# A change to a kernel

A Trainium2 kernel in Tile for eight cores. Each change is traced through the code before it is run; then its result is given, and at the end why.

## The inputs

From the reference program:

~~~python
kernel_name = 'mk_seq_postln_d1_jaxref_r8_83b021'
~~~

The reference program's inputs, by name, type and shape, before any split over the cores:

~~~text
L0_attn_embeddings: bfloat16 [8, 512, 128]
L0_attn_W_Q: bfloat16 [128, 128]
L0_attn_W_K: bfloat16 [128, 128]
L0_attn_W_V: bfloat16 [128, 128]
L0_ffn_gate_w: bfloat16 [128, 8]
L0_ffn_gate_b: bfloat16 [8]
L0_ffn_w1: bfloat16 [8, 128, 512]
L0_ffn_b1: bfloat16 [8, 512]
L0_ffn_w2: bfloat16 [8, 512, 128]
L0_ffn_b2: bfloat16 [8, 128]
L0_ffn_ln_g: bfloat16 [128]
L0_ffn_ln_b: bfloat16 [128]
~~~

## The kernel

This version passes the check below.

~~~python
import concourse.bass as bass
import concourse.tile as tile
from concourse import mybir
from concourse.libnrt import (
    PhysicalAddress,
    get_dma_mask_from_physical,
    logical_to_physical_core_id,
)
F32 = mybir.dt.float32
BF16 = mybir.dt.bfloat16
ALU = mybir.AluOpType
ACT = mybir.ActivationFunctionType
AX = mybir.AxisListType
ET = mybir.EngineType
NEG = -1.0e30
EPS = 1e-5
TEMP = 0.9
def input_shard_spec():
    return {"L0_attn_embeddings": (("core_a", "core_b", "hbm"), None, None)}
def _bcast(ap, parts):
    a = ap.unsqueeze(0)
    return a.broadcast_to([parts, *a.shape[1:]])
def kernel(tc, ins, outs):
    nc = tc.nc
    V, S, T, G = nc.vector, nc.scalar, nc.tensor, nc.gpsimd
    emb = ins["L0_attn_embeddings"]
    out = outs[0]
    scale = 1.0 / float(128.0) ** 0.5
    with (
        tc.sbuf_pool(name="const", bufs=1) as cp,
        tc.sbuf_pool(name="work", bufs=4) as wk,
        tc.sbuf_pool(name="hid", bufs=6) as hp,
        tc.psum_pool(name="ps", bufs=1) as ps,
    ):
        uid = [0]
        def bank(n):
            uid[0] += 1
            return ps.tile([128, 512], F32, name=f"b{uid[0]}", offset=2048 * n)
        def bankh(n):
            uid[0] += 1
            return ps.tile([128, 1024], BF16, name=f"b{uid[0]}", offset=2048 * n)
        def big(n):
            uid[0] += 1
            return ps.tile([128, 2, 512], F32, name=f"b{uid[0]}", offset=4096 * n)
        x_sb = cp.tile([128, 4, 128], BF16, name="x_sb")
        wq = cp.tile([128, 128], BF16, name="wq")
        wk_ = cp.tile([128, 128], BF16, name="wk")
        wva = cp.tile([128, 144], BF16, name="wva")
        gw = cp.tile([128, 8], BF16, name="gw")
        gb = cp.tile([128, 8], BF16, name="gb")
        w1 = cp.tile([128, 8, 512], BF16, name="w1")
        w1p = cp.tile([128, 8, 512], BF16, name="w1p")
        w2 = cp.tile([128, 8, 4, 128], BF16, name="w2")
        b2 = cp.tile([128, 2, 128], BF16, name="b2")
        lng = cp.tile([128, 128], BF16, name="lng")
        lnb = cp.tile([128, 128], BF16, name="lnb")
        w1d = ins["L0_ffn_w1"]
        w2d = ins["L0_ffn_w2"]
        def pairs(ap):
            return ap[256:512].rearrange("(i q t) d -> t q i d", i=2, t=2)
        def load_w1(es):
            nc.sync.dma_start(out=w1[:, es], in_=w1d[es].rearrange("e d f -> d e f"))
        def load_w2(es):
            nc.sync.dma_start(out=w2[:, es], in_=w2d[es].rearrange("e (p q) d -> p e q d", q=4))
        S.preload_act_table_set("natural_log_exp_and_others")
        V.memset(b2[:], 0.0)
        x_pr = cp.tile([128, 2, 2, 128], BF16, name="x_pr")
        nc.sync.dma_start(out=x_pr[:], in_=emb[0].rearrange("(a p c) d -> p a c d", a=2, c=2))
        nc.sync.dma_start(out=wq[:], in_=ins["L0_attn_W_Q"][:, :])
        nc.sync.dma_start(out=wk_[:], in_=ins["L0_attn_W_K"][:, :])
        nc.sync.dma_start(out=wva[:, 0:128], in_=ins["L0_attn_W_V"][:, :])
        nc.sync.dma_start(out=gw[:], in_=ins["L0_ffn_gate_w"][:, :])
        nc.sync.dma_start(out=x_sb[:, 0:2], in_=emb[0, 0:256].rearrange("(c p) d -> p c d", p=128))
        load_w1(slice(0, 1))
        row = cp.tile([128, 8, 512], BF16, name="row")
        def load_row(es):
            nc.sync.dma_start(out=row[:, es], in_=_bcast(w1d[es, 127, :], 128))
        load_row(slice(0, 2))
        load_w1(slice(1, 2))
        nc.sync.dma_start(out=gb[:], in_=_bcast(ins["L0_ffn_gate_b"][:], 128))
        nc.sync.dma_start(out=w1p[127:128].rearrange("o e f -> o (e f)"),
                          in_=ins["L0_ffn_b1"][:, :].rearrange("e f -> (e f)").unsqueeze(0))
        load_row(slice(2, 4))
        load_w1(slice(2, 4))
        for t in range(2):
            nc.sync.dma_start(out=x_sb[64 * t:64 * t + 64, 2:4], in_=pairs(emb[0])[t])
        load_w2(slice(0, 2))
        load_row(slice(4, 6))
        load_w1(slice(4, 6))
        load_w2(slice(2, 4))
        load_row(slice(6, 8))
        load_w1(slice(6, 8))
        load_w2(slice(4, 8))
        for k in range(2):
            nc.sync.dma_start(out=b2[8 * k:8 * k + 8, k], in_=ins["L0_ffn_b2"][:, :])
        nc.sync.dma_start(out=lnb[:], in_=_bcast(ins["L0_ffn_ln_b"][:], 128))
        nc.sync.dma_start(out=lng[:], in_=_bcast(ins["L0_ffn_ln_g"][:], 128))
        gath = [cp.tile([64, 7, 2, 128] if c > 1 else [128, 7, 128], BF16, name=f"gath{c}") for c in range(4)]
        groups = [list(range(8))]
        with (
            tc.collective(replica_groups=groups, shared_outs=[g[:] for g in gath], sems=4) as cc,
            tc.manual_schedule(engines={ET.PE, ET.Activation, ET.DVE, ET.Pool}),
        ):
            recv = cc.sems
            negones = cp.tile([128, 128], BF16, name="negones")
            V.memset(negones[:], -1.0)
            ident = cp.tile([128, 128], BF16, name="ident")
            V.memset(ident[:], 0.0)
            dummy = cp.tile([128, 1], F32, name="dummy")
            V.memset(dummy[:], 0.0)
            G.affine_select(out=ident[:], in_=ident[:], compare_op=ALU.not_equal, fill=1.0,
                            base=0, pattern=[[-1, 128]], channel_multiplier=1)
            wide = negones[:].unsqueeze(1).broadcast_to([128, 2, 128])
            wt = bank(7)
            def warm(k, wt=wt):
                for _ in range(k):
                    T.matmul(wt[:, 0:256].rearrange("p (a b) -> p a b", b=128), negones[:], wide)
            warm(8)
            maskq = cp.tile([128, 128], BF16, name="maskq")
            V.memset(maskq[:], 0.0)
            G.affine_select(out=maskq[:], in_=maskq[:], compare_op=ALU.is_ge, fill=NEG,
                            base=0, pattern=[[-1, 128]], channel_multiplier=1)
            maskp = cp.tile([128, 128], BF16, name="maskp")
            V.memset(maskp[:], 0.0)
            for t in range(2):
                G.affine_select(out=maskp[64 * t:64 * t + 64], in_=maskp[64 * t:64 * t + 64],
                                compare_op=ALU.is_ge, fill=NEG, base=t, pattern=[[-1, 128]], channel_multiplier=2)
            epst = cp.tile([128, 1], F32, name="epst")
            V.memset(epst[:], EPS)
            pbs = cp.tile([128, 2, 128], BF16, name="pbs")
            V.memset(pbs[:], 0.0)
            ones = cp.tile([128, 128], BF16, name="ones")
            V.memset(ones[:], 1.0)
            mhalf = cp.tile([128, 1], F32, name="mhalf")
            V.memset(mhalf[:], -0.5)
            va = cp.tile([128, 4, 137], BF16, name="va")
            V.memset(va[:, :, 136:137], 1.0)
            x1b = cp.tile([128, 4, 128], BF16, name="x1b")
            V.memset(x1b[:, :, 127:128], 1.0)
            tieb = cp.tile([128, 8], F32, name="tieb")
            for e in range(8):
                V.memset(tieb[:, e:e + 1], -1e-6 * e)
            xt = cp.tile([128, 512], BF16, name="xt")
            qt = cp.tile([128, 512], BF16, name="qt")
            kt = cp.tile([128, 512], BF16, name="kt")
            xt_ps = [bankh(0), bankh(1)]
            for a in range(2):
                for b in range(2):
                    T.transpose(xt_ps[a][:, b * 128:(b + 1) * 128], x_pr[:, a, b, :], ident[:])
            for i in range(2):
                S.copy(xt[:, i * 128:(i + 1) * 128].rearrange("d (p c) -> d p c", c=2),
                       xt_ps[0][:, 0:256].rearrange("d (c i p) -> d i p c", c=2, i=2)[:, i])
            V.tensor_copy(xt[:, 256:512].rearrange("d (p c) -> d p c", c=2),
                          xt_ps[1][:, 0:256].rearrange("d (c p) -> d p c", c=2))
            xtp = cp.tile([128, 256], BF16, name="xtp")
            V.tensor_copy(xtp[:].rearrange("d (i t q) -> d i t q", i=2, t=2),
                          xt_ps[1][:, 0:256].rearrange("d (t i q) -> d i t q", t=2, i=2))
            warm(1)
            for i in range(2):
                hs = slice(i * 128, (i + 1) * 128)
                q_ps, k_ps = bank(2 + 2 * i), bank(3 + 2 * i)
                T.matmul(q_ps[:, 0:128], wq[:], xt[:, hs])
                T.matmul(k_ps[:, 0:128], wk_[:], xt[:, hs])
                S.activation(qt[:, hs], q_ps[:, 0:128], ACT.Copy, scale=scale)
                V.tensor_copy(kt[:, hs], k_ps[:, 0:128])
            wvt_ps = bankh(6)
            T.transpose(wvt_ps[:, 0:128], wva[:, 0:128], ident[:])
            wvt = cp.tile([128, 128], BF16, name="wvt")
            S.copy(wvt[:], wvt_ps[:, 0:128])
            G.tensor_copy(wva[:, 136:144], gw[:])
            q2_ps = bank(0)
            T.matmul(q2_ps[:, 0:256], wq[:], xtp[:])
            S.activation(qt[:, 256:512], q2_ps[:, 0:256], ACT.Copy, scale=scale)
            csgb = cp.tile([128, 16], F32, name="csgb")
            def sm():
                sm_ps = bank(6)
                T.matmul(sm_ps[:, 0:8], wvt[:], gw[:])
                T.matmul(sm_ps[:, 8:16], ones[:], gw[:])
                S.copy(wva[:, 128:136], sm_ps[:, 0:8])
                S.copy(csgb[:, 0:8], sm_ps[:, 8:16])
            def k_hi():
                k2_ps = bank(1)
                T.matmul(k2_ps[:, 0:256], wk_[:], xt[:, 256:512])
                V.tensor_copy(kt[:, 256:512], k2_ps[:, 0:256])
            xe = cp.tile([128, 4, 136], F32, name="xe")
            G.tensor_copy(xe[:, 0:2, 0:128], x_sb[:, 0:2])
            sp = [None] * 4
            nm = [wk.tile([128, 1], F32, name="nm") for _ in range(4)]
            pq = [wk.tile([128, 512], BF16, name="pq") for _ in range(4)]
            pt = [wk.tile([128, 512], BF16, name="pt") for _ in range(4)]
            def s_mm(i, n):
                k = (i + 1) * 128
                sp[i] = bank(n)[:, 0:k]
                q = qt[:, i * 128:(i + 1) * 128]
                mask = (maskp if i > 1 else maskq)[:]
                if i == 0:
                    T.matmul(sp[i], ident[:], mask, start=True, stop=False)
                T.matmul(sp[i], q, kt[:, 0:k], start=(i > 0), stop=(i == 0))
                if i:
                    T.matmul(sp[i][:, k - 128:k], ident[:], mask, start=False, stop=True)
                if i == 3:
                    return lambda: V.tensor_reduce(nm[i][:], sp[i], AX.X, ALU.max, negate=True)
                V.tensor_reduce(nm[i][:], sp[i], AX.X, ALU.max, negate=True)
            def exps(i):
                S.activation(pq[i][:, 0:(i + 1) * 128], sp[i], ACT.Exp, bias=nm[i][:])
            def p_t(i, n):
                tp = bankh(n)
                for j in range(i + 1):
                    js = slice(j * 128, (j + 1) * 128)
                    T.transpose(tp[:, js], pq[i][:, js], ident[:])
                return lambda copy: copy(pt[i][:, 0:(i + 1) * 128], tp[:, 0:(i + 1) * 128])
            w1q = w1p[:].rearrange("d e (p q) -> d e q p", q=4)
            s_mm(0, 2)
            k_hi()
            sm()
            s_mm(1, 3)
            exps(0)
            def sub(e, eng=G):
                eng.tensor_tensor(w1p[0:127, e, :], w1[0:127, e, :], row[0:127, e, :], ALU.subtract)
            sub(0)
            def vproj(a):
                v_ps = bank(6 + a)
                for b in range(2):
                    c = 2 * a + b
                    T.matmul(v_ps[:, b * 144:b * 144 + 144], xt[:, c * 128:(c + 1) * 128], wva[:])
                if a:
                    for b in range(2):
                        T.matmul(v_ps[:, 288 + 8 * b:296 + 8 * b], xtp[:, b * 128:(b + 1) * 128], wva[:, 136:144])
                v3 = v_ps[:, 0:288].rearrange("p (b n) -> p b n", b=2)
                yield
                S.copy(va[:, 2 * a:2 * a + 2, 0:136], v3[:, :, 0:136])
                if a == 0:
                    S.copy(xe[:, 0:2, 128:136], v3[:, :, 136:144])
                else:
                    S.copy(xe[:, 2:4, 128:136], v_ps[:, 288:304].rearrange("p (b n) -> p b n", b=2))
                yield
            v0, v1 = vproj(0), vproj(1)
            next(v0), next(v0)
            exps(1)
            cp0 = p_t(0, 0)
            cp0(V.tensor_copy)
            s_mm(2, 4)
            s_tail = s_mm(3, 5)
            y = cp.tile([128, 4, 136], F32, name="y")
            mv = cp.tile([128, 4, 2], F32, name="mv")
            rstd = cp.tile([128, 4], F32, name="rstd")
            x1T = cp.tile([128, 4, 128], BF16, name="x1T")
            logit = cp.tile([128, 4, 8], F32, name="logit")
            m8 = cp.tile([128, 4, 8], F32, name="m8")
            p = cp.tile([128, 4, 8], F32, name="p")
            acc = cp.tile([128, 4, 128], F32, name="acc")
            xb = cp.tile([128, 4, 128], F32, name="xb")
            op = [None] * 4
            def pv(i, n):
                op[i] = bank(n)
                for j in range(i + 1):
                    T.matmul(op[i][:, 0:137], pt[i][:, j * 128:(j + 1) * 128], va[:, j, :],
                             start=(j == 0), stop=(j == i))
            def ln1(i):
                V.scalar_tensor_tensor(y[:, i, :], xe[:, i, :], op[i][:, 136:137], op[i][:, 0:136],
                                       ALU.mult, ALU.add)
                er2 = wk.tile([128, 1], F32, name="er2")
                V.tensor_scalar(er2[:], op[i][:, 136:137], EPS, op[i][:, 136:137], ALU.mult, ALU.mult)
                yield
                bs = wk.tile([128, 6], F32, name="bs")
                V.bn_stats(bs[:], y[:, i, 0:128])
                yield
                V.bn_aggr(mv[:, i, :], bs[:])
                yield
                ve = wk.tile([128, 1], F32, name="ve")
                if i == 0:
                    S.activation(ve[:], mv[:, i, 1:2], ACT.Ln, bias=er2[:])
                    S.activation(rstd[:, i:i + 1], ve[:], ACT.Exp, scale=-0.5)
                else:
                    V.tensor_scalar(ve[:], mv[:, i, 1:2], er2[:], None, ALU.add)
                    G.tensor_tensor(rstd[:, i:i + 1], ve[:], mhalf[:], ALU.pow)
                yield
                V.tensor_scalar(x1b[:, i, 0:127], y[:, i, 0:127], mv[:, i, 0:1], rstd[:, i:i + 1],
                                ALU.subtract, ALU.mult)
                yield
            x1tp = {}
            def x1t_copy(i, copy):
                copy(x1T[:, i, :], x1tp[i][:, 0:128])
            def x1t_mm(i, n, copy):
                x1tp[i] = tp = bankh(n)
                T.transpose(tp[:, 0:128], x1b[:, i, :], ident[:])
                if copy is not None:
                    x1t_copy(i, copy)
            def gate(a, n0, n1):
                t2 = slice(2 * a, 2 * a + 2)
                sh = [128, 2, 8]
                cs = csgb[:, 0:8].unsqueeze(1).broadcast_to(sh)
                gbb = csgb[:, 8:16].unsqueeze(1).broadcast_to(sh)
                lg = logit[:, t2, :]
                V.tensor_tensor(lg, cs, mv[:, t2, 0:1].broadcast_to(sh), ALU.mult)
                yield
                V.tensor_tensor(lg, y[:, t2, 128:136], lg, ALU.subtract)
                yield
                V.tensor_tensor(lg, lg, rstd[:, t2].unsqueeze(2).broadcast_to(sh), ALU.mult)
                yield
                V.tensor_tensor(lg, lg, gbb, ALU.add)
                yield
                for i in (2 * a, 2 * a + 1):
                    V.max(m8[:, i, :], logit[:, i, :])
                yield
                nb = wk.tile([128, 2], F32, name="nb")
                V.tensor_tensor(nb[:], m8[:, t2, 0], m8[:, t2, 1], ALU.add)
                kp = wk.tile(sh, F32, name="kp")
                V.tensor_tensor(kp[:], lg, m8[:, t2, 1:2].broadcast_to(sh), ALU.is_ge)
                yield
                z = wk.tile(sh, F32, name="z")
                V.scalar_tensor_tensor(z[:], lg, 2.0, nb[:].unsqueeze(2).broadcast_to(sh), ALU.mult, ALU.subtract)
                if a:
                    yield
                th = wk.tile(sh, F32, name="th")
                S.activation(th[:], z[:], ACT.Tanh, scale=0.5 / TEMP)
                yield
                V.tensor_scalar(th[:], th[:], 0.5, 0.5, ALU.mult, ALU.add)
                yield
                V.tensor_tensor(p[:, t2, :], kp[:], th[:], ALU.mult)
                pb = pbs[:, a, :]
                V.tensor_tensor(pb[:, 0:16].rearrange("p (a e) -> p a e", a=2), kp[:], th[:], ALU.mult)
                yield
                tp = bankh(n0)
                T.transpose(tp[:, 0:128], pb, ident[:])
                pT = wk.tile([128, 128], BF16, name="pT")
                (V.tensor_copy if a == 0 else S.copy)(pT[:], tp[:, 0:128])
                yield
                bp = bank(n1)
                T.matmul(bp[:, 0:256], pT[:], b2[:].rearrange("k a d -> k (a d)"))
                bpv = bp[:, 0:256].rearrange("p (a d) -> p a d", a=2)
                if a == 0:
                    V.tensor_tensor(acc[:, t2, :], bpv, acc[:, t2, :], ALU.add)
                else:
                    S.copy(acc[:, t2, :], bpv)
                yield
            def resid(i):
                G.tensor_scalar(xb[:, i, :], y[:, i, 0:128], mv[:, i, 0:1], rstd[:, i:i + 1], ALU.subtract, ALU.mult)
                G.tensor_tensor(xb[:, i, :], xb[:, i, :], lnb[:], ALU.add)
            w1q = w1p[:].rearrange("d e (p q) -> d e q p", q=4)
            hps, hsb = {}, {}
            def ffn1(i, a, n, bs=(0, 1)):
                for b in bs:
                    h_ps = bank(2 * n + b)
                    for f in range(4):
                        T.matmul(h_ps[:, f * 128:(f + 1) * 128], w1q[:, 2 * a + b, f, :], x1T[:, i, :])
                    h = hp.tile([128, 512], BF16, name="h")
                    S.activation(h[:], h_ps[:], ACT.Gelu)
                    hsb[i, a, b] = h
            yb = {}
            def ffn2(i, a, n, n2=None):
                y_ps = bank(n)
                yb[i, a] = ys = [y_ps[:, 0:128], y_ps[:, 128:256] if n2 is None else bank(n2)[:, 0:128]]
                for b in range(2):
                    e = 2 * a + b
                    h = hsb[i, a, b]
                    for f in range(4):
                        T.matmul(ys[b], h[:, f * 128:(f + 1) * 128], w2[:, e, f, :],
                                 start=(f == 0), stop=(f == 3))
            acc2 = cp.tile([128, 128], F32, name="acc2")
            zs = [cp.tile([128, 128], F32, name=f"z{k}") for k in range(2)]
            def combine(i, a, g=None):
                for b in range(2):
                    e = 2 * a + b
                    if i == 3 and a > 1 and b:
                        S.activation(zs[a - 2][:], yb[i, a][b], ACT.Copy, scale=p[:, i, e:e + 1])
                        G.tensor_tensor(acc2[:], acc2[:], zs[a - 2][:], ALU.add)
                        continue
                    dst = acc2[:] if i == 3 and b else acc[:, i, :]
                    if (e == 0 and i < 2) or (e == 1 and i == 3):
                        V.tensor_scalar(dst, yb[i, a][b], p[:, i, e:e + 1], None, ALU.mult)
                    else:
                        V.scalar_tensor_tensor(dst, yb[i, a][b], p[:, i, e:e + 1], dst, ALU.mult, ALU.add)
                    if b == 0 and g is not None:
                        go(g)
            def moments(src):
                bs = wk.tile([128, 6], F32, name="bs")
                V.bn_stats(bs[:], src)
                yield
                uid[0] += 1
                mv2 = cp.tile([128, 2], F32, name=f"mv2_{uid[0]}")
                V.bn_aggr(mv2[:], bs[:])
                yield
                return mv2
            def rsqrt(mv2):
                ve = wk.tile([128, 1], F32, name="ve")
                G.tensor_scalar(ve[:], mv2[:, 1:2], EPS, None, ALU.add)
                rs2 = wk.tile([128, 1], F32, name="rs2")
                G.tensor_tensor(rs2[:], ve[:], mhalf[:], ALU.pow)
                return rs2
            def finish(i):
                t = wk.tile([128, 128], F32, name="t")
                u = wk.tile([128, 128], F32, name="u")
                res = wk.tile([128, 128], BF16, name="res")
                if i < 3:
                    mv2 = yield from moments(acc[:, i, :])
                    rs2 = rsqrt(mv2)
                    V.scalar_tensor_tensor(u[:], acc[:, i, :], mv2[:, 0:1], lng[:], ALU.subtract, ALU.mult)
                    yield
                    V.scalar_tensor_tensor(t[:], u[:], rs2[:], xb[:, i, :], ALU.mult, ALU.add)
                    yield
                    mv3 = yield from moments(t[:])
                    rs3 = rsqrt(mv3)
                    yield
                    (V if i == 0 else G).tensor_scalar(res[:], t[:], mv3[:, 0:1], rs3[:], ALU.subtract, ALU.mult)
                else:
                    mv2 = yield from moments(acc[:, i, :])
                    sg = wk.tile([128, 1], F32, name="sg")
                    S.activation(sg[:], mv2[:, 1:2], ACT.Sqrt, bias=epst[:])
                    V.scalar_tensor_tensor(u[:], acc[:, i, :], mv2[:, 0:1], lng[:], ALU.subtract, ALU.mult)
                    e2 = wk.tile([128, 1], F32, name="e2")
                    V.tensor_scalar(e2[:], mv2[:, 1:2], EPS, EPS, ALU.add, ALU.mult)
                    V.scalar_tensor_tensor(t[:], xb[:, i, :], sg[:], u[:], ALU.mult, ALU.add)
                    mv3 = yield from moments(t[:])
                    sg3 = wk.tile([128, 1], F32, name="sg3")
                    S.activation(sg3[:], mv3[:, 1:2], ACT.Sqrt, bias=e2[:])
                    rs3 = wk.tile([128, 1], F32, name="rs3")
                    V.reciprocal(rs3[:], sg3[:])
                    V.tensor_scalar(res[:], t[:], mv3[:, 0:1], rs3[:], ALU.subtract, ALU.mult)
                if i == 1:
                    yield
                ts = slice(i * 128, (i + 1) * 128)
                for arm in tc.SwitchCoreId([ET.Pool, ET.SP], n=256):
                    rank = arm.logical % 8
                    base = arm.logical - rank
                    if rank:
                        dst = logical_to_physical_core_id(base, arm.node_id_4)
                        pa = PhysicalAddress.from_phys(dst, node_id=arm.node_id_4)
                        moves = [(gath[i][:, rank - 1], res[:])]
                        if i > 1:
                            moves = [(gath[i][:, rank - 1, t], res[64 * t:64 * t + 64]) for t in range(2)]
                        for dst_ap, src_ap in moves:
                            cc.remote_dma(
                                dst_ap, src_ap, remote_sem=recv[i], pid=pa.pnc, routing_id=pa.rid,
                                dma_engine_mask=get_dma_mask_from_physical(arm.pa.phys, dst),
                            )
                    else:
                        cc.wait_entry_barrier(synchronizes=[gath[i][:]])
                        if i > 1:
                            nc.sync.dma_start(out=pairs(out[0])[:, :, i - 2], in_=res[:])
                        else:
                            nc.sync.dma_start(out=out[0, ts], in_=res[:])
                        inc = sum(
                            get_dma_mask_from_physical(
                                logical_to_physical_core_id(base + k, arm.node_id_4), arm.pa.phys
                            ).bit_count()
                            for k in range(1, 8)
                        )
                        cc.wait_inc(recv[i], 2 * inc if i > 1 else inc, acquire=[gath[i][:]])
                        if i > 1:
                            nc.sync.dma_start(out=out[1:8, ts].rearrange("r (q t) d -> q r (t d)", t=2),
                                              in_=gath[i][:].rearrange("q r t d -> q r (t d)"))
                        else:
                            nc.sync.dma_start(out=out[1:8, ts].rearrange("r p d -> p r d"), in_=gath[i][:])
                yield
            def run(*gens):
                live = list(gens)
                while live:
                    for g in list(live):
                        if next(g, g) is g:
                            live.remove(g)
            def some(queue, k):
                while queue and k:
                    if next(queue[0], queue) is queue:
                        queue.pop(0)
                    else:
                        k -= 1
            L = [ln1(i) for i in range(4)]
            def go(g, k=1):
                for _ in range(k):
                    next(g, None)
            def once(*fns):
                for f in fns:
                    f()
                yield
            pv(0, 6)
            cp1 = p_t(1, 1)
            go(L[0])
            exps(2)
            cp1(S.copy)
            next(v1)
            go(L[0], 3)
            s_tail()
            go(L[0])
            pv(1, 3)
            cp2 = p_t(2, 4)
            exps(3)
            S.preload_act_table(ACT.Gelu)
            x1t_mm(0, 2, None)
            go(L[1])
            x1t_copy(0, V.tensor_copy)
            go(L[1], 3)
            G.tensor_tensor(csgb[:, 8:16], gb[:], tieb[:], ALU.add)
            G.tensor_copy(xe[:, 2:4, 0:128], x_sb[:, 2:4])
            sub(1, V)
            cp3 = p_t(3, 5)
            ffn1(0, 0, 0)
            next(v1)
            cp2(S.copy)
            pv(2, 6)
            cp3(S.copy)
            g0, g1 = gate(0, 4, 4), gate(1, 4, 4)
            go(L[1])
            x1t_mm(1, 3, None)
            go(g0, 2)
            pv(3, 7)
            go(g0)
            x1t_copy(1, V.tensor_copy)
            sub(2, V)
            ffn1(1, 0, 1)
            for e in range(3, 6):
                sub(e)
            go(g0)
            go(L[2])
            go(g0)
            go(L[3])
            go(g0, 2)
            ffn1(0, 1, 0)
            go(L[2])
            go(L[3])
            go(L[2])
            go(L[3])
            go(L[2])
            go(g0)
            go(L[3])
            ffn2(0, 0, 5)
            go(g1)
            go(g0)
            go(g1)
            combine(0, 0)
            ffn1(1, 1, 1)
            ffn2(1, 0, 6)
            go(L[2])
            combine(1, 0, g1)
            go(g1)
            sub(6)
            ffn1(0, 2, 0)
            ffn2(0, 1, 7)
            go(g0)
            sub(7, V)
            ffn1(1, 2, 1)
            ffn2(1, 1, 5)
            x1t_mm(2, 4, None)
            combine(0, 1, once(lambda: go(L[3]), lambda: x1t_copy(2, V.tensor_copy)))
            go(g1)
            combine(1, 1, g1)
            go(g1)
            ffn1(0, 3, 0)
            go(g1)
            ffn2(0, 2, 6)
            go(g0)
            combine(0, 2, g1)
            ffn1(1, 3, 1)
            ffn2(1, 2, 7)
            x1t_mm(3, 4, V.tensor_copy)
            combine(1, 2, g1)
            for i in range(4):
                resid(i)
            F = [finish(i) for i in range(4)]
            ffn1(2, 0, 0)
            ffn2(0, 3, 5)
            combine(0, 3)
            ffn1(2, 1, 1)
            go(g1)
            ffn2(1, 3, 6)
            go(F[0])
            combine(1, 3, F[0])
            ffn1(2, 2, 0)
            go(g1)
            ffn2(2, 0, 7)
            go(F[0])
            go(F[1])
            combine(2, 0, F[1])
            ffn1(2, 3, 1)
            ffn2(2, 1, 5)
            go(F[0])
            go(F[1])
            combine(2, 1, F[0])
            ffn1(3, 0, 0)
            ffn2(2, 2, 6)
            go(F[0])
            go(F[1])
            combine(2, 2, F[1])
            go(F[0])
            ffn1(3, 1, 1)
            ffn2(2, 3, 7)
            go(F[1], 2)
            combine(2, 3, F[0])
            go(F[1])
            ffn1(3, 2, 0)
            ffn2(3, 0, 5)
            go(F[2], 2)
            combine(3, 0, F[2])
            go(F[1])
            ffn1(3, 3, 1)
            ffn2(3, 1, 6)
            combine(3, 1)
            go(F[2])
            ffn2(3, 2, 7, 0)
            combine(3, 2)
            go(F[2])
            ffn2(3, 3, 1, 4)
            combine(3, 3)
            S.activation(dummy[:], dummy[:], ACT.Sqrt)
            go(F[2], 2)
            V.tensor_tensor(acc[:, 3, :], acc[:, 3, :], acc2[:], ALU.add)
            go(F[3])
            go(F[2], 9)
            go(F[3], 20)
~~~

## The check

Each version is built for the chip and then run in the instruction-level simulator with its race detector on. The run must end, and the outputs must be finite and agree with the reference within bounds. A version can fail by a data race, a semaphore race, a deadlock, NaN or inf, wrong values, a read of memory that it has not written, or a refusal by the build. The simulator fills memory that was never written with NaN and refuses most reads of bytes that still belong to an earlier tile. Tile gives a tile its slot at its first write; tiles of one tag take their slots in the order in which the code first writes them, while other ready work may be reordered; a deadlock over slots is found when the kernel is built. The race detector takes semaphore waits and drains, with what follows from them, as order. Queue order serves between TensorE's matmuls and transposes, except in the row-tile case below; on another engine it does not order a compute instruction's write after an earlier compute instruction's read, whatever the distance. It also counts as data races, when nothing orders them, two engines on one PSUM bank and 32-partition quadrant, reads included; two matmuls from different row tiles of one tiling mode into one bank and quadrant; and two Pool instructions in which different Q7 cores both read or both write the same 16 partitions, the cores being counted from each operand's start partition. A wait on an engine's compute instruction covers its earlier compute instructions. Most reads of SBUF or PSUM bytes last written under another tensor's name are refused, padding included.

## Change 1, to the kernel above

~~~diff
--- before.py
+++ after.py
@@ -218,6 +218,7 @@
             def sub(e, eng=G):
                 eng.tensor_tensor(w1p[0:127, e, :], w1[0:127, e, :], row[0:127, e, :], ALU.subtract)
             sub(0)
+            sub(1)
             def vproj(a):
                 v_ps = bank(6 + a)
                 for b in range(2):
@@ -476,46 +477,47 @@
             pv(0, 6)
             cp1 = p_t(1, 1)
             go(L[0])
+            cp1(S.copy)
             exps(2)
-            cp1(S.copy)
             next(v1)
             go(L[0], 3)
             s_tail()
             go(L[0])
             pv(1, 3)
-            cp2 = p_t(2, 4)
+            sub(2)
+            warm(3)
             exps(3)
             S.preload_act_table(ACT.Gelu)
             x1t_mm(0, 2, None)
+            cp2 = p_t(2, 4)
             go(L[1])
             x1t_copy(0, V.tensor_copy)
             go(L[1], 3)
+            sub(3, V)
             G.tensor_tensor(csgb[:, 8:16], gb[:], tieb[:], ALU.add)
             G.tensor_copy(xe[:, 2:4, 0:128], x_sb[:, 2:4])
-            sub(1, V)
+            ffn1(0, 0, 0)
             cp3 = p_t(3, 5)
-            ffn1(0, 0, 0)
+            cp2(S.copy)
             next(v1)
-            cp2(S.copy)
+            ffn1(0, 1, 1)
             pv(2, 6)
             cp3(S.copy)
             g0, g1 = gate(0, 4, 4), gate(1, 4, 4)
             go(L[1])
-            x1t_mm(1, 3, None)
+            x1t_mm(1, 4, None)
             go(g0, 2)
             pv(3, 7)
             go(g0)
             x1t_copy(1, V.tensor_copy)
-            sub(2, V)
-            ffn1(1, 0, 1)
-            for e in range(3, 6):
+            ffn1(1, 0, 0)
+            for e in range(4, 6):
                 sub(e)
             go(g0)
             go(L[2])
             go(g0)
             go(L[3])
             go(g0, 2)
-            ffn1(0, 1, 0)
             go(L[2])
             go(L[3])
             go(L[2])
~~~

### Trace

1. The diff, hunk by hunk.
   - Hunk 1: `sub(1)` on Pool after `sub(0)`; it writes `w1p[0:127, 1]`.
   - Hunk 2a: `cp1(S.copy)` moves ahead of `exps(2)` (PSUM bank 1, `pt[1]`).
   - Hunk 2b: `sub(2)` on Pool and `warm(3)` on PE (tile `wt`, bank 7) are added before `exps(3)`. `cp2 = p_t(2, 4)` moves after `x1t_mm(0, 2, None)` (banks 4, 2).
   - Hunk 2c: `sub(3, V)` is added and `sub(1, V)` goes. `ffn1(0, 0, 0)` moves before `p_t(3, 5)`, and `cp2(S.copy)` before `next(v1)`.
   - Hunk 2d: `ffn1(0, 1, 1)` is placed early, in banks 2 and 3 (it was in banks 0 and 1, later). `x1t_mm(1, 4, None)` uses bank 4 instead of 3. `ffn1(1, 0, 0)` uses banks 0 and 1. `sub(2, V)` goes, and the loop becomes `range(4, 6)`. Tag `h` gets a new order.

2. Is every `w1p` expert subtracted once and before use? `sub` runs for 0, 1 and 2 on Pool, 3 on Vector, 4 and 5 on Pool, then `sub(6)` and `sub(7, V)`: eight, none twice. `ffn1(0, 0, 0)` uses experts 0 and 1; `ffn1(0, 1, 1)` uses 2 and 3. All four subtractions are written before those calls, so these are tracked read-after-write dependencies. The operands are SBUF tiles, which Pool and Vector may both read. The `w1` and `row` DMAs for experts 2 and 3 are traced above the loads for 4 to 7. This closes.

3. Moving `cp1(S.copy)`: it reads bank 1, written by the transposes of `p_t(1, 1)`, whose source `pq[1]` comes from `exps(1)`, earlier. `exps(2)` reads `sp[2]` in bank 4, also already written. Scalar runs both in the new order with no cycle. It closes on `cp1 = p_t(1, 1)` standing before it.

4. Who else owns bank 7 around `warm(3)`? The tile is created by `wt = bank(7)` and bound by `def warm(k, wt=wt)`. `warm(8)` writes it first and `warm(1)` again before the Q/K projections. Its accesses used to end there. With the new line, its last access is `warm(3)`.

5. The next tile at bank 7 is in `vproj(1)`: `v_ps = bank(6 + a)` gives `bank(7)`, byte offset 2048*7 = 14336, the same bytes as `wt`. Calling `vproj(1)` runs nothing, since it is a generator; `next(v0), next(v0)` advances only v0. The first `next(v1)` is in the tail, after `exps(2)`, and issues there the matmuls into `v_ps[:, 0:288]` and `[:, 288:304]`.

6. Program order on PE in the new text is therefore: `warm(8)`, `warm(1)`, ..., `pv(0, 6)`, `p_t(1, 1)` transposes, the first `next(v1)` matmuls into `v_ps`, `pv(1, 3)`, `warm(3)` into `wt`, `x1t_mm(0, 2, None)`, and so on. The second `next(v1)`, which copies `v_ps` to `va` and `xe`, comes later still, after `cp2(S.copy)`.

7. Can `v_ps` get its place before `warm(3)`? A tile takes its slot at its first write, which for `v_ps` is the first matmul of `next(v1)`. The place still belongs to `wt`, whose release depends on all its accessors, `warm(3)` among them. So the `v_ps` matmul waits for the release of `wt`, and that release waits for `warm(3)`.

8. Could PE run `warm(3)` ahead of the `v_ps` matmuls? The region is `tc.manual_schedule(engines={ET.PE, ET.Activation, ET.DVE, ET.Pool})`, so the PE stream keeps the written order and `warm(3)` stands behind the blocked matmul. The cycle is: `v_ps` first write, release of `wt`, `warm(3)`, PE order, `v_ps` first write. Nothing in the printed lines cuts it: `warm` has no rebinding of `wt`, and no new `bank(7)` is made for the call.

9. Would it be harmless if the builder let both tiles live at one offset? Even then `warm(3)` would overwrite columns 0 to 255 of bank 7 between the V projection and its copy `S.copy(va[:, 2 * a:2 * a + 2, 0:136], v3[:, :, 0:136])`; the Trainium skill's PSUM page says a first matmul of a group overwrites the data. `va` chunks 2 and 3 would become products of minus ones. So neither reading passes.

10. Remaining banks. `p_t(2, 4)` comes after `exps(2)` has read bank 4. `x1t_mm(0, 2, None)` uses bank 2, whose `sp`/`q_ps` readers are past. `ffn1(0, 1, 1)` takes bank 2 after `x1t_copy(0, V.tensor_copy)` and bank 3 after the first `go(L[1])` read `op[1]`, both written earlier. `x1t_mm(1, 4, None)` follows `cp2(S.copy)`, and gate's `bankh(4)` follows `x1t_copy(1, ...)`. `p_t(3, 5)` follows `exps(3)`. These close.

11. Tag `h`, six slots: new order (0,0), (0,1), (1,0), two each, fills all six. (1,1) comes after `ffn2(0, 0, 5)` has freed two. (0,2) comes after `ffn2(1, 0, 6)` freed two, while the (0,1) pair is still held until `ffn2(0, 1, 7)` behind it. With slots taken from a free pool this fits; strict rotation, where (0,2) would wait for `ffn2(0, 1, 7)`, is left open. The forecast does not rest on it.

12. Weighing: one fault is certain on every schedule. `warm(3)` revives `wt` after its bank was handed to `vproj(1)`, and PE order holds the release behind the waiter. The build should find a slot deadlock before any value is computed. Silent overwriting or a refused stale access is the less likely form.

Verdict before the run: it deadlocks (chance of passing: 3 in 100).

### Result

The version deadlocked.

~~~text
concourse.bass_interp.DeadlockException: Deadlock detected!
Tile b20_316 (needed by I-317, InstMatmult from kernel.py::226) is waiting for a slot of tag 'offset=14336 bytes=2048 bufs=1 align_bytes=32' of pool 'ps' (bufs=1); all of that tag's slots are held by b1_166.
If the tiles on a line above must be live at the same time, raise bufs= for their tag or give some of them another tag.
If tiles on the same bytes must be live at the same time, give one of them other bytes, for example with offset= or a larger ring window.
Core 0, ins I-318, InstMatmult from kernel.py::226 deadlocked waiting for instruction I-317, InstMatmult from kernel.py::226 to start in instruction I-318
Core 0, ins I-319, InstMatmult from kernel.py::229 deadlocked waiting for instruction I-317, InstMatmult from kernel.py::226 to start in instruction I-319
Core 0, ins I-319, InstMatmult from kernel.py::229 deadlocked waiting for instruction I-318, InstMatmult from kernel.py::226 to start in instruction I-319
Core 0, ins I-320, InstMatmult from kernel.py::229 deadlocked waiting for instruction I-319, InstMatmult from kernel.py::229 to start in instruction I-320
Core 0, ins I-330, InstMatmult from kernel.py::258 deadlocked waiting for instruction I-320, InstMatmult from kernel.py::229 to start in instruction I-330
Core 0, ins I-331, InstMatmult from kernel.py::258 deadlocked waiting for instruction I-330, InstMatmult from kernel.py::258 to start in instruction I-331
Core 0, ins I-333, InstMatmult from kernel.py::117 deadlocked waiting for instruction I-331, InstMatmult from kernel.py::258 to start in instruction I-333
Core 0, ins I-334, InstMatmult from kernel.py::117 deadlocked waiting for instruction I-333, InstMatmult from kernels/tile_own_7
~~~

## Trying a fix

Steps 7 and 8 found this: b20_316 is the `v_ps` of `vproj(1)`, b1_166 is `wt`, both at offset 14336, and I-317 is the blocked V matmul. The three matmuls need a separate tile on an idle bank; bank 0 is idle from `cp0` until `ffn1(0, 0, 0)`.

~~~diff
--- before.py
+++ after.py
@@ -486,5 +486,5 @@
             pv(1, 3)
             sub(2)
-            warm(3)
+            warm(3, bank(0))
             exps(3)
             S.preload_act_table(ACT.Gelu)
~~~

The last access to `wt` is again `warm(1)`, so `v_ps` can take bank 7. The new tile waits only for the copy of `p_t(0, 0)`, which `pv(0, 6)` already needs, and is released before `ffn1(0, 0, 0)`. The other moved banks close by recount. Tag `h` is the remaining risk: `ffn1(0, 2, 0)` needs the pair freed by `ffn2(1, 0, 6)` while the older (0, 1) pair is held, which a free pool allows. Chance of passing: 88 in 100.

The patched version passed the check.

The run confirms the new bank; the patched version was not run on a chip. The patch cures the fault and gives up no part of the change. It adds no wait that `pv(0, 6)` does not already bring. Bank 1, idle between `cp1(S.copy)` and `ffn1(0, 0, 0)`, would serve as well. The run tests all hunks together and proves none of them alone.

## Why change 1 failed

By Tile's slot allocation, a tile placed by offset waits at its first write for the last use of the earlier tile on its bytes. Where one manually ordered stream holds both, that use has to stand before the first write. Before the change it did: `warm(1)` was the last call on `wt`, and no `warm` call followed the first `next(v1)`.

On a chip. The build stops while the instructions are being ordered, so no program exists and nothing reaches a chip.

The trace in hindsight. The forecast was right, and by the true cause. Steps 5 to 8 decided it, and they hold.

One detail of step 9 is false, and the forecast does not rest on it: `warm(3)` would write columns 0 to 255, while the copy of `va` chunk 3 reads columns 144 to 279, so its last 24 columns would keep the V projection. The rest of step 9 is a what-if about two live tiles on the same bytes; the build stopped before it could matter, and it was not run.

Step 11 left strict rotation of the `h` slots open. The patched version differs only at `warm(3)` and passed, so the `h` slots cause no deadlock, and the bank checks of step 10 agree with the run.

To carry over. When a change adds a late call to a helper that holds a fixed-offset tile, check whether another tile on any of its bytes is first written, on the same manually ordered engine, after the helper's tile was first written and before the new call. If so, the old tile's release waits behind the new tile's first write.
